# A change to a kernel

A Trainium2 kernel in raw Bass. Each change is traced through the code before it is run; then its result is given, and at the end why.

## The inputs

From the reference program:

~~~python
kernel_name = 'mk_flamingo_gated_d1_seqx_r4_070a16'
~~~

The reference program's inputs, by name, type and shape:

~~~text
x: float32 [16, 112, 256]
ctx_1024: float32 [16, 375, 256]
mask_BxS2_if0: int32 [16, 375]
g_xattn: float32 [1]
g_ffn: float32 [1]
L0_xattn_Wq: float32 [256, 256]
L0_xattn_Wk: float32 [256, 256]
L0_xattn_Wv: float32 [256, 256]
L0_xattn_Wo: float32 [256, 256]
L0_xattn_bo: float32 [256]
L0_ffn_ln_w: float32 [256]
L0_ffn_ln_b: float32 [256]
L0_ffn_router_w: float32 [256, 8]
L0_ffn_gate_w: float32 [8, 256, 512]
L0_ffn_up_w: float32 [8, 256, 512]
L0_ffn_down_w: float32 [8, 512, 256]
L0_ffn_sh_gate: float32 [256, 512]
L0_ffn_sh_up: float32 [256, 512]
L0_ffn_sh_down: float32 [512, 256]
~~~

## The kernel

This version passes the check below. Parts that the changes do not touch are left out, as marked.

~~~python
from contextlib import ExitStack
import concourse.bass as bass
from concourse import mybir
F32 = mybir.dt.float32
BF16 = mybir.dt.bfloat16
I32 = mybir.dt.int32
U32 = mybir.dt.uint32
ALU = mybir.AluOpType
ACT = mybir.ActivationFunctionType
AX = mybir.AxisListType
B, S, D = 16, 112, 256
NK = 375
H, HD = 16, 16
E, FF = 8, 512
EPS = 1e-5
P = 128
T = B * S
KC = D // P
FC = FF // P
KEY_CHUNKS = [(0, 128), (128, 128), (256, NK - 256)]
HH = H // 2
PARTS = 3
K_PARTS = [0, 1, 2, 0, 1, 0]
Q_PARTS = [0, 0, 0, 1, 1, 2]
NPAIR = len(K_PARTS)
ROWS = NPAIR * HD
SHIFT_ROWS = 2
STACK = ROWS + SHIFT_ROWS
VW = HD + 1
HQ = HH * S
NB = 4 * S // 32
G, GB = 4, 4
GT = GB * S
TILES = (T + E * (P - 1)) // P
XROW = D + 1
NOBODY = 1 << 20
def build(nc, x, ctx, g_xattn, g_ffn, Wq, Wk, Wv, Wo, bo, ln_w, ln_b, router_w, gate_w, up_w, down_w,
          sh_gate, sh_up, sh_down, out):
    stack = ExitStack()
    with stack:
        def sem(name):
            return stack.enter_context(nc.semaphore(name))
        def sb(name, shape, dt=F32, scope=stack):
            return scope.enter_context(nc.sbuf_tensor(name, shape, dt))
        def bank(name, n=1):
            return stack.enter_context(nc.psum_tensor(name, [P, n * 512], F32))
        def need(eng, s, count):
            if not (isinstance(count, int) and count <= 0):
# ... lines 49 to 62 stand in the diff
        su = sb("su", [P, KC, FF])
        sd = sb("sd", [P, FC, D])
        rw = sb("rw", [P, KC, E])
# ... lines 66 to 68 left out
        gates = sb("gates", [P, 2])
# ... lines 70 to 77 left out
        negmax = sb("negmax", [S, H])
        mparts = sb("mparts", [S, H, SHIFT_ROWS], BF16)
        lower = sb("lower", [S, S])
        ones = sb("ones", [S, P])
# ... lines 82 to 110 stand in the diff
        scaled = sb("scaled", [P, NB, 32], scope=s1)
# ... lines 112 to 117 stand in the diff
        xe = sb("xe", [S, B, XROW], scope=s2)
        silu = [sb(f"silu{p}", [P, GT], scope=s2) for p in range(2)]
        hT = sb("hT", [P, FC, GT], scope=s2)
# ... lines 121 to 127 left out
        before = sb("before", [S, B + 1, E], scope=s2)
# ... lines 129 to 142 left out
        gact = sb("gact", [P, FF], scope=s2)
        hrow = sb("hrow", [P, FF], scope=s2)
        hrT = sb("hrT", [P, FC, P], scope=s2)
# ... lines 146 to 156 stand in the diff
        w2_in = sem("w2_in")
# ... lines 158 to 175 stand in the diff
        xn_ok, xt_done, xt_ok = sem("xn_ok"), sem("xt_done"), sem("xt_ok")
# ... lines 177 to 184 stand in the diff
        mt_done, mt_ok = sem("mt_done"), sem("mt_ok")
        sc_done, exp_ok, pv_done = sem("sc_done"), sem("exp_ok"), sem("pv_done")
        turned_ok, rec_ok, scaled_ok, att_ok = sem("turned_ok"), sem("rec_ok"), sem("scaled_ok"), sem("att_ok")
        wo_done, x2_ok = sem("wo_done"), sem("x2_ok")
        const_ok, s2_init, s2_fill = sem("const_ok"), sem("s2_init"), sem("s2_fill")
# ... lines 190 to 208 left out
        def stats(ve, first):
# ... lines 210 to 213 left out
            nc.vector.tensor_tensor(tmp[:, cols], me, mo, ALU.subtract).then_inc(lnv, 1)
            nc.vector.tensor_tensor(var[:, cols], ve_, vo, ALU.add).then_inc(lnv, 1)
            ve.wait_ge(lnv, first + 3)
# ... lines 217 to 219 left out
            ve.wait_ge(lnv, first + 6)
            nc.vector.scalar_tensor_tensor(out=var[:, cols], in0=tmp[:, cols], scalar=0.25, in1=var[:, cols],
# ... lines 222 to 227 stand in the diff
                src = ctx[bass.ds(b, 1)]
                sp.dma_start(cin[p][:, 0:2, :], src[:, 0:256, :].rearrange("a (c p) d -> p (a c) d", p=P))\
# ... lines 230 to 290 stand in the diff
                    sp.dma_start(kst[p][row:row + n * HD, hh * HH * NK:(hh + 1) * HH * NK],
                                 src[:, 0:n].rearrange("a t d e k -> (a t d) (e k)")).then_inc(k_in[p][hh], 16)
                    row += n * HD
# ... lines 294 to 312 stand in the diff
                sp.dma_start(out_rows[:, bass.ds(GB * g, GB), :], xall[:, bass.ds(GB * g, GB), :]).then_inc(resid_out, 16)
            def load_rows(t, p):
                need(sp, xst_done, t - 1)
                need(sp, who_ok, t - 1)
                sp.dma_start(xs[p][:, :], xs_dram[bass.ds(t * P, P), :]).then_inc(xs_in[p], 16)
            sp.wait_ge(scat, 16 * B)
# ... lines 319 to 325 left out
        def _(pe):
            def tr(out_, in_, n):
                return nc.tensor.transpose(out_, in_, ident[0:n, 0:n])
# ... lines 329 to 338 left out
            for g in range(4):
                for o in range(KC):
                    mm = tr((b3, b4)[g // 2][:, (g % 2) * D + o * P:(g % 2) * D + (o + 1) * P],
                            woX[:, o, g].rearrange("p j two d -> p (j two d)"), P)
# ... lines 343 to 382 stand in the diff
                    if bb == 0:
                        need(pe, xt_ok, i)
                    for k in range(KC):
# ... lines 386 to 398 left out
                project_q(0, o)
# ... lines 400 to 412 stand in the diff
                need(pe, x2_ok, b - 2 + hh)
                for h in range(HH):
                    hd = hh * HH + h
                    mm = nc.tensor.transpose(b7.bitcast(BF16)[ROWS:STACK, h * S:(h + 1) * S], mparts[:, hd, :],
                                             identb[0:S, 0:S])
                mm.then_inc(mt_done, 1)
            def scores(b, p, hh, c):
                n = 6 * b + 3 * hh + c
# ... lines 421 to 437 stand in the diff
                        for j in range(4):
                            h = 4 * g + j
                            col = (2 * hh + g) * S
                            mm = nc.tensor.matmul(b6[32 * j:32 * j + VW, col:col + S], vst[p][0:n, c, hh * HH + h, :],
                                                  pT[hh][0:n, c, h * S:(h + 1) * S], start=(c == 0), stop=(c == 2))
                mm.then_inc(pv_done, 1)
            def output(b, turns):
                pe.wait_ge(att_ok, b + 1)
                pe.wait_ge(mt_ok, turns)
                for g in range(4):
# ... lines 448 to 487 stand in the diff
                pe.wait_ge(xfb_ok, g + 1)
                need(pe, y_ok, 2 * g - 2)
                for k in range(KC):
# ... lines 491 to 516 left out
            def down(g, last=False):
                pe.wait_ge(h_ok, FC * g + FC)
                for j in range(2):
# ... lines 520 to 524 left out
                    for i in range(2):
                        for f in range(FC):
                            at = (2 * j + i) * S
# ... lines 528 to 616 left out
        def _(act):
            def copy(o, i_, scale=1.0):
                return nc.scalar.activation(o, i_, ACT.Copy, scale=scale)
# ... lines 620 to 628 left out
            copy(wvT[:, :, :].rearrange("p k d -> p (k d)"), b1).then_inc(wT_ok, 1)
            act.wait_ge(wT_done, 3)
            for ko in range(4):
# ... lines 632 to 666 stand in the diff
                act.wait_ge(xt_done, 2 * i + 2)
                copy(xnT[:, :, bass.ds(2 * S * i, 2 * S)], b6[:, 0:4 * S].rearrange("p (k n) -> p k n", k=KC))\
                    .then_inc(xt_ok, 1)
            def q_part(g, o):
                act.wait_ge(qmm, 2 * g + o + 1)
                need(act, q_out[o], 16 * NPAIR * g)
                copy(qp[o][:, 0, :], (b0, b1)[o][:, 0:GT]).then_inc(q1_ok, 1)
# ... lines 674 to 683 left out
            def exps(b, hh, c):
                n = KEY_CHUNKS[c][1]
                act.wait_ge(sc_done, 6 * b + 3 * hh + c + 1)
# ... lines 687 to 708 stand in the diff
                act.wait_ge(q_out[p], 16 * NPAIR * G)
# ... lines 710 to 720 stand in the diff
            def silu_chunk(g, f):
# ... lines 722 to 724 left out
                nc.scalar.activation(silu[f % 2][:, :], (b3, b5)[f % 2][:, 0:GT], ACT.Silu).then_inc(silu_ok, 1)
# ... lines 726 to 751 left out
            tile(TILES - 1, last=True)
        @block.vector
        def _(ve):
# ... lines 755 to 761 stand in the diff
                last = nc.vector.tensor_copy(woX[:, o, :, :, 0, :], wraw[:, 3, o, :].rearrange("p (g j d) -> p g j d", g=4, j=4))
            last.then_inc(wox_ok, 1)
# ... lines 764 to 801 stand in the diff
                need(ve, xt_done, b - 1)
                nc.vector.tensor_scalar(xn[p][:, :], xall[:, bass.ds(b, 1), :].rearrange("p a n -> p (a n)"),
                                        mean[:, bass.ds(b, 1)], rstd[:, bass.ds(b, 1)],
                                        ALU.subtract, ALU.mult).then_inc(xn_ok, 1)
# ... lines 806 to 812 left out
            def q_rest(g, o):
                ve.wait_ge(q1_ok, 2 * g + o + 1)
                need(ve, q3_ok, 2 * g - 1 + o)
                nc.vector.tensor_tensor(qr[o][:, :], (b0, b1)[o][:, 0:GT], qp[o][:, 0, :], ALU.subtract).then_inc(qr_ok, 1)
            for o in range(2):
                q_rest(0, o)
# ... lines 819 to 831 stand in the diff
                ve.wait_ge(red, 16 * b + (hh + 1) * HH)
                need(ve, mt_done, 2 * b + hh - 1)
                nc.vector.tensor_copy(mparts[:, own, 0], negmax[:, own]).then_inc(mp1, 1)
                ve.wait_ge(mp1, 2 * b + hh + 1)
                nc.vector.tensor_tensor(mparts[:, own, 1], negmax[:, own], mparts[:, own, 0], ALU.subtract)\
                    .then_inc(mp_ok, 1)
            def turn_out(b):
                ve.wait_ge(pv_done, 2 * b + 2)
                need(ve, scaled_ok, b)
                nc.vector.transpose(turned[:, :, :].rearrange("p a n -> p (a n)"), b6[:, 0:4 * S]).then_inc(turned_ok, 1)
                ve.wait_ge(turned_ok, b + 1)
                nc.vector.reciprocal(rec[:, :], turned[:, :, HD]).then_inc(rec_ok, 1)
# ... lines 844 to 847 left out
            def add_attention(b):
                ve.wait_ge(wo_done, b + 1)
                xb = xall[:, bass.ds(b, 1), :].rearrange("p a n -> p (a n)")
                nc.vector.scalar_tensor_tensor(out=xb, in0=b7[0:S, 0:D], scalar=tanhs[0:S, 0:1], in1=xb,
# ... lines 852 to 886 stand in the diff
            def normalise(g):
                need(ve, base_ok, g)
                for i in range(GB):
                    b = bass.ds(GB * g + i, 1)
                    nc.vector.tensor_scalar(xn2[:, i, :], xall[:, b, :].rearrange("p a n -> p (a n)"), mean[:, b], rstd[:, b],
                                            ALU.subtract, ALU.mult).then_inc(xn2_ok, 1)
                need(ve, xft_done, 2 * g)
                for i in range(GB):
                    ve.wait_ge(xn2_ok, GB * g + i + 1)
# ... lines 896 to 1039 left out
        def _(pool):
# ... lines 1041 to 1044 left out
            nc.gpsimd.memset(woX[:, :, :, :, :, :], 0.0).then_inc(fill_ok, 1)
            nc.gpsimd.memset(zrow[:, 0:D], 0.0).then_inc(fill_ok, 1)
            nc.gpsimd.memset(zrow[:, D:XROW].bitcast(I32), NOBODY).then_inc(fill_ok, 1)
            nc.gpsimd.memset(mhalf[:, :], -0.5).then_inc(fill_ok, 1)
            nc.gpsimd.memset(ones[:, :], 1.0).then_inc(fill_ok, 1)
            pool.wait_ge(fill_ok, 5)
            nc.gpsimd.affine_select(out=lower[:, :], in_=ones[:, 0:S], compare_op=ALU.is_gt, fill=0.0, base=0,
                                    pattern=[[1, S]], channel_multiplier=-1).then_inc(const_ok, 1)
# ... lines 1053 to 1067 stand in the diff
            pool.wait_ge(rs_ok, 1)
            nc.gpsimd.tensor_tensor(rstd[:, :], tmp[:, :], mhalf[:, :], ALU.pow).then_inc(rs_ok, 1)
            def q_parts(g, o):
                pool.wait_ge(q2_ok, 2 * g + o + 1)
                nc.gpsimd.tensor_tensor(qp[o][:, 2, :], qr[o][:, :], qp[o][:, 1, :], ALU.subtract).then_inc(q3_ok, 1)
            for o in range(2):
                q_parts(0, o)
# ... lines 1075 to 1088 stand in the diff
            pool.wait_ge(tb_ok, 1)
            pool.wait_ge(xn_ok, B)
            nc.gpsimd.tensor_tensor(xall[:, :, :], xall[:, :, :], bo_b[:, None, :].broadcast_to([S, B, D]),
                                    ALU.add).then_inc(xb_ok, 1)
            def scale_out(b):
                pool.wait_ge(rec_ok, b + 1)
# ... lines 1095 to 1103 stand in the diff
                nc.gpsimd.memset(resid[p][:, :], 0.0).then_inc(s2_fill, 1)
# ... lines 1105 to 1176 left out
~~~

## The check

Each version is built for the chip and then run in the instruction-level simulator with its race detector on. The run must end, and the outputs must be finite and agree with the reference within bounds. A version can fail by a data race, a semaphore race, a deadlock, NaN or inf, wrong values, a read of memory that it has not written, or a refusal by the build. The simulator fills memory that was never written with NaN and refuses most reads of bytes that still belong to an earlier tile.

## Change 1, to the kernel above

~~~diff
--- before.py
+++ after.py
@@ -49,14 +49,12 @@
                 eng.wait_ge(s, count)
         k_dram = nc.dram_tensor("k_parts_dram", [B, 2, PARTS, HD, HH, NK], BF16).ap()
         q_dram = nc.dram_tensor("q_parts_dram", [B, 2, NPAIR, HD, HH, S], BF16).ap()
-        v_dram = nc.dram_tensor("v_dram", [B, P, 3 * H * VW], F32).ap()
         xs_dram = nc.dram_tensor("sorted_rows_dram", [TILES * P, XROW], F32).ap()
         resid_dram = nc.dram_tensor("resid_dram", [T, D], F32).ap()
         ident = sb("ident", [P, P])
         identb = sb("identb", [P, P], BF16)
         woT = sb("woT", [P, 4, D])
         xall = sb("xall", [S, B, D])
-        eg = sb("eg", [P, E, KC, FF])
         eu = sb("eu", [P, E, KC, FF])
         ed = sb("ed", [P, E, FC, D])
         sg = sb("sg", [P, KC, FF])
@@ -82,29 +80,26 @@
         iota_e = sb("iota_e", [S, E])
         iota_t = sb("iota_t", [P, TILES])
         start_t = sb("start_t", [P, TILES])
+        s1 = ExitStack()
+        cin = [sb(f"cin{p}", [P, 3, D], scope=s1) for p in range(2)]
+        ctxT = [sb(f"ctxT{p}", [P, KC, NK + 1], scope=s1) for p in range(2)]
+        kp = sb("kp", [P, 2, PARTS, NK], BF16, scope=s1)
+        kr = sb("kr", [P, 2, NK], scope=s1)
+        vst = [sb(f"vst{p}", [P, 3, H, VW], scope=s1) for p in range(2)]
+        wkT = sb("wkT", [P, KC, D], scope=s1)
+        wvT = sb("wvT", [P, KC, D], scope=s1)
+        zrow = sb("zrow", [P, XROW], scope=s1)
+        kst = [sb(f"kst{p}", [STACK, H * NK + 16], BF16, scope=s1) for p in range(2)]
+        qst = [sb(f"qst{p}", [STACK, H * S], BF16, scope=s1) for p in range(2)]
         s0 = ExitStack()
-        cin = [sb(f"cin{p}", [P, 3, D], scope=s0) for p in range(2)]
-        ctxT = [sb(f"ctxT{p}", [P, KC, NK + 1], scope=s0) for p in range(2)]
-        kp = [sb(f"kp{p}", [P, 2, PARTS, NK], BF16, scope=s0) for p in range(2)]
-        kr = [sb(f"kr{p}", [P, 2, NK], scope=s0) for p in range(2)]
-        vg = [sb(f"vg{p}", [P, 3, H, VW], scope=s0) for p in range(2)]
         wqT = sb("wqT", [P, KC, D], scope=s0)
-        wkT = sb("wkT", [P, KC, D], scope=s0)
-        wvT = sb("wvT", [P, KC, D], scope=s0)
-        zrow = sb("zrow", [P, XROW], scope=s0)
-        s0a = ExitStack()
-        wraw = sb("wraw", [P, 4, KC, D], scope=s0a)
-        woX = sb("woX", [P, KC, 4, 4, 2, HD], scope=s0a)
-        s0a.close()
+        wraw = sb("wraw", [P, 4, KC, D], scope=s0)
+        woX = sb("woX", [P, KC, 4, 4, 2, HD], scope=s0)
         xn = [sb(f"xn{p}", [S, D], scope=s0) for p in range(2)]
         xnT = sb("xnT", [P, KC, T], scope=s0)
         qp = [sb(f"qp{p}", [P, PARTS, GT], BF16, scope=s0) for p in range(2)]
         qr = [sb(f"qr{p}", [P, GT], scope=s0) for p in range(2)]
         s0.close()
-        s1 = ExitStack()
-        kst = [sb(f"kst{p}", [STACK, H * NK + 16], BF16, scope=s1) for p in range(2)]
-        qst = [sb(f"qst{p}", [STACK, H * S], BF16, scope=s1) for p in range(2)]
-        vst = [sb(f"vst{p}", [P, 3, H, VW], scope=s1) for p in range(2)]
         pT = [sb(f"pT{hh}", [P, 3, HQ], scope=s1) for hh in range(2)]
         turned = sb("turned", [P, NB, 32], scope=s1)
         rec = sb("rec", [P, NB], scope=s1)
@@ -112,6 +107,7 @@
         att = sb("att", [P, 4 * S], scope=s1)
         s1.close()
         s2 = ExitStack()
+        eg = sb("eg", [P, E, KC, FF], scope=s2)
         xn2 = sb("xn2", [S, GB, D], scope=s2)
         xf = sb("xf", [S, GB, D], scope=s2)
         xfT = sb("xfT", [P, KC, T], scope=s2)
@@ -146,11 +142,10 @@
         resid = [sb(f"resid{p}", [P, D], scope=s2) for p in range(2)]
         orow = [sb(f"orow{p}", [P, D], scope=s2) for p in range(2)]
         s2.close()
-        pair = [bank("pairA", 2), bank("pairB", 2)]
-        single = [bank(f"single{n}") for n in range(4)]
-        b0, b1 = pair[0][:, 0:512], pair[0][:, 512:1024]
-        b2, b3 = pair[1][:, 0:512], pair[1][:, 512:1024]
-        b4, b5, b6, b7 = (s[:, :] for s in single)
+        pair = bank("pair", 2)
+        single = [bank(f"single{n}") for n in range(2, 8)]
+        b0, b1 = pair[:, 0:512], pair[:, 512:1024]
+        b2, b3, b4, b5, b6, b7 = (s[:, :] for s in single)
         ident_z, ident_ok, identb_ok = sem("ident_z"), sem("ident_ok"), sem("identb_ok")
         fill_ok = sem("fill_ok")
         w_in = sem("w_in")
@@ -158,18 +153,10 @@
         x_in, small_in, sh_in = sem("x_in"), sem("small_in"), sem("sh_in")
         exp_in = sem("exp_in")
         zero_out = sem("zero_out")
-        ones_v = sem("ones_v")
+        ones_v, turn_base = sem("ones_v"), sem("turn_base")
         wox_ok = sem("wox_ok")
         wT_done, wT_ok = sem("wT_done"), sem("wT_ok")
         woT_done, woT_ok = sem("woT_done"), sem("woT_ok")
-        cin_in = [sem(f"cin_in{p}") for p in range(2)]
-        ct_done = sem("ct_done")
-        ct_a, ct_v = sem("ct_a"), sem("ct_v")
-        kmm, vmm = sem("kmm"), sem("vmm")
-        k1_ok, kr_ok, k2_ok, k3_ok = sem("k1_ok"), sem("kr_ok"), sem("k2_ok"), sem("k3_ok")
-        v_a, v_v = sem("v_a"), sem("v_v")
-        k_out = [sem(f"k_out{p}") for p in range(2)]
-        v_out = [sem(f"v_out{p}") for p in range(2)]
         st_ok = sem("st_ok")
         lnv = sem("lnv")
         rs_ok = sem("rs_ok")
@@ -177,8 +164,14 @@
         qmm, q1_ok, qr_ok, q2_ok, q3_ok = sem("qmm"), sem("q1_ok"), sem("qr_ok"), sem("q2_ok"), sem("q3_ok")
         q_out = [sem(f"q_out{p}") for p in range(2)]
         tanh_ok, tb_ok, xb_ok = sem("tanh_ok"), sem("tb_ok"), sem("xb_ok")
+        cin_in = [sem(f"cin_in{p}") for p in range(2)]
+        ct_done = sem("ct_done")
+        ct_a, ct_v = sem("ct_a"), sem("ct_v")
+        kmm, vmm = sem("kmm"), sem("vmm")
+        k1_ok, kr_ok, k2_ok, k3_ok = sem("k1_ok"), sem("kr_ok"), sem("k2_ok"), sem("k3_ok")
+        v_a, v_v = sem("v_a"), sem("v_v")
+        k_out = [sem(f"k_out{o}") for o in range(2)]
         k_in = [[sem(f"k_in{p}{hh}") for hh in range(2)] for p in range(2)]
-        v_in = [sem(f"v_in{p}") for p in range(2)]
         ones_k = sem("ones_k")
         smax, red = sem("smax"), sem("red")
         mp1, mp_ok = sem("mp1"), sem("mp_ok")
@@ -222,6 +215,8 @@
                                            op0=ALU.mult, op1=ALU.add).then_inc(lnv, 1)
         STATS_STEPS = 7
         block = stack.enter_context(nc.Block())
+        def exists(b):
+            return not isinstance(b, int) or b < B
         @block.sync
         def _(sp):
             def load_ctx(b, p):
@@ -230,61 +225,29 @@
                     .then_inc(cin_in[p], 16)
                 sp.dma_start(cin[p][0:NK - 256, 2, :], src[:, 256:NK, :].rearrange("a p d -> (a p) d"))\
                     .then_inc(cin_in[p], 16)
+            def load_ctx_after(b, p):
+                sp.wait_ge(ct_done, 2 * b - 2)
+                load_ctx(b, p)
             def weight(dst, w):
                 return sp.dma_start(dst, w.rearrange("(k p) d -> p k d", p=P))
             weight(wraw[:, 0], Wk).then_inc(w_in, 16)
+            load_ctx(0, 0)
             weight(wraw[:, 1], Wv).then_inc(w_in, 16)
-            load_ctx(0, 0)
+            sp.dma_start(xall[:, :, :], x.rearrange("b s d -> s b d")).then_inc(x_in, 16)
             load_ctx(1, 1)
             weight(wraw[:, 2], Wq).then_inc(w2_in, 16)
             weight(wraw[:, 3], Wo).then_inc(w2_in, 16)
-            sp.dma_start(xall[:, :, :], x.rearrange("b s d -> s b d")).then_inc(x_in, 16)
             for dst, src in ((bo_b, bo), (lnw, ln_w), (lnb, ln_b)):
                 sp.dma_start(dst[:, :], src.rearrange("(a d) -> a d", a=1).broadcast_to([S, D])).then_inc(small_in, 16)
-            sp.dma_start(gates[:, 0:1], g_xattn.rearrange("(a d) -> a d", a=1).broadcast_to([P, 1]))\
-                .then_inc(small_in, 16)
-            sp.dma_start(gates[:, 1:2], g_ffn.rearrange("(a d) -> a d", a=1).broadcast_to([P, 1]))\
-                .then_inc(small_in, 16)
-            sp.wait_ge(fill_ok, 3)
-            for t in range(TILES):
-                sp.dma_start(xs_dram[t * P:(t + 1) * P, :], zrow[:, :]).then_inc(zero_out, 16)
-            def store_and_load(b, p, i, load):
-                sp.wait_ge(k3_ok, b + 1)
-                sp.dma_start(k_dram[bass.ds(b, 1)].rearrange("a h t d e k -> (d e) (a h t) k"),
-                             kp[p][:, :, :, :].rearrange("p h t k -> p (h t) k")).then_inc(k_out[p], 16)
-                sp.wait_ge(v_a, b + 1)
-                sp.wait_ge(v_v, b + 1)
-                sp.dma_start(v_dram[bass.ds(b, 1)].rearrange("a p n -> (a p) n"),
-                             vg[p][:, :, :, :].rearrange("p c h w -> p (c h w)")).then_inc(v_out[p], 16)
-                if load:
-                    sp.wait_ge(ct_done, 2 * b + 2)
-                    load_ctx(b + 2, p)
-            with sp.Fori(0, B // 2 - 1) as i:
-                for p in range(2):
-                    store_and_load(2 * i + p, p, i, True)
-                for dst, w in ((eg, gate_w), (eu, up_w), (ed, down_w)):
-                    sp.dma_start(dst[:, bass.ds(i, 1), :, :],
-                                 w[bass.ds(i, 1)].rearrange("e (k p) f -> p e k f", p=P)).then_inc(exp_in, 16)
-            for b in (B - 2, B - 1):
-                store_and_load(b, b % 2, B // 2 - 1, False)
-            for dst, w in ((eg, gate_w), (eu, up_w), (ed, down_w)):
-                sp.dma_start(dst[:, E - 1], w[E - 1].rearrange("(k p) f -> p k f", p=P)).then_inc(exp_in, 16)
-            for dst, w in ((sg, sh_gate), (su, sh_up), (sd, sh_down), (rw, router_w)):
-                weight(dst[:, :, :], w).then_inc(sh_in, 16)
-            with sp.Fori(0, G) as g:
-                for o in range(2):
-                    sp.wait_ge(q3_ok, 2 * g + o + 1)
-                    for j, part in enumerate(Q_PARTS):
-                        dst = q_dram[bass.ds(GB * g, GB), o, j].rearrange("b d e q -> (d e) b q")
-                        sp.dma_start(dst, qp[o][:, part, :].rearrange("p (b q) -> p b q", q=S))\
-                            .then_inc(q_out[o], 16)
-            for p in range(2):
-                sp.wait_ge(k_out[p], 16 * B // 2)
-                sp.wait_ge(v_out[p], 16 * B // 2)
-                sp.wait_ge(q_out[p], 16 * NPAIR * G)
-            sp.wait_ge(zero_out, 16 * TILES)
-            def load_kq(b, p, hh):
+            for n, gate in enumerate((g_xattn, g_ffn)):
+                sp.dma_start(gates[:, n:n + 1], gate.rearrange("(a d) -> a d", a=1).broadcast_to([P, 1])).then_inc(small_in, 16)
+            def store_keys(b, o):
+                sp.wait_ge(k3_ok, 2 * b + o + 1)
+                sp.dma_start(k_dram[bass.ds(b, 1), o].rearrange("a t d e k -> (d e) (a t) k"), kp[:, o, :, :])\
+                    .then_inc(k_out[o], 16)
+            def load_stack(b, p, hh):
                 need(sp, sc_done, 6 * b - 12 + 3 * hh + 3)
+                sp.wait_ge(k_out[hh], 16 * b + 16)
                 src = k_dram[bass.ds(b, 1), hh]
                 row = 0
                 for n in (3, 2, 1):
@@ -294,19 +257,57 @@
                 sp.dma_start(qst[p][0:ROWS, hh * HQ:(hh + 1) * HQ],
                              q_dram[bass.ds(b, 1), hh].rearrange("a t d e q -> (a t d) (e q)"))\
                     .then_inc(k_in[p][hh], 16)
-            def load_v(b, p):
-                need(sp, pv_done, 2 * b - 2)
-                sp.dma_start(vst[p][:, :, :, :].rearrange("p c h w -> p (c h w)"),
-                             v_dram[bass.ds(b, 1)].rearrange("a p n -> (a p) n")).then_inc(v_in[p], 16)
-            def load_batch(b, p):
-                load_kq(b, p, 0)
-                load_kq(b, p, 1)
-                load_v(b, p)
-            load_batch(0, 0)
-            load_batch(1, 1)
-            with sp.Fori(1, B // 2) as i:
-                load_batch(2 * i, 0)
-                load_batch(2 * i + 1, 1)
+            store_keys(0, 0)
+            store_keys(0, 1)
+            load_ctx_after(2, 0)
+            for g in range(G):
+                for o in range(2):
+                    sp.wait_ge(q3_ok, 2 * g + o + 1)
+                    for j, part in enumerate(Q_PARTS):
+                        dst = q_dram[GB * g:GB * g + GB, o, j].rearrange("b d e q -> (d e) b q")
+                        sp.dma_start(dst, qp[o][:, part, :].rearrange("p (b q) -> p b q", q=S)).then_inc(q_out[o], 16)
+                if g == 0:
+                    store_keys(1, 0)
+                    store_keys(1, 1)
+                    load_ctx_after(3, 1)
+            for o in range(2):
+                sp.wait_ge(q_out[o], 16 * NPAIR * G)
+            for hh in range(2):
+                load_stack(0, 0, hh)
+            for hh in range(2):
+                load_stack(1, 1, hh)
+            sp.wait_ge(fill_ok, 3)
+            with sp.Fori(0, TILES) as t:
+                sp.dma_start(xs_dram[bass.ds(t * P, P), :], zrow[:, :]).then_inc(zero_out, 16)
+            def batch(b, p):
+                if exists(b + 2):
+                    store_keys(b + 2, 0)
+                    store_keys(b + 2, 1)
+                    load_stack(b + 2, p, 0)
+                    load_stack(b + 2, p, 1)
+                if exists(b + 4):
+                    load_ctx_after(b + 4, p)
+            def expert(e):
+                for dst, w in ((eu, up_w), (ed, down_w)):
+                    sp.dma_start(dst[:, bass.ds(e, 1), :, :],
+                                 w[bass.ds(e, 1)].rearrange("e (k p) f -> p e k f", p=P)).then_inc(exp_in, 16)
+            batch(0, 0)
+            batch(1, 1)
+            with sp.Fori(1, B // 2 - 2) as i:
+                batch(2 * i, 0)
+                expert(i - 1)
+                batch(2 * i + 1, 1)
+            for b in range(B - 4, B):
+                batch(b, b % 2)
+            for e in range(B // 2 - 3, E):
+                expert(e)
+            for dst, w in ((sg, sh_gate), (su, sh_up), (sd, sh_down), (rw, router_w)):
+                weight(dst[:, :, :], w).then_inc(sh_in, 16)
+            sp.wait_ge(x2_ok, B)
+            sp.wait_ge(zero_out, 16 * TILES)
+            with sp.Fori(0, E) as e:
+                sp.dma_start(eg[:, bass.ds(e, 1), :, :],
+                             gate_w[bass.ds(e, 1)].rearrange("e (k p) f -> p e k f", p=P)).then_inc(exp_in, 16)
             out_rows = resid_dram.rearrange("(b s) d -> s b d", s=S)
             with sp.Fori(0, G) as g:
                 sp.wait_ge(y_ok, 2 * g + 2)
@@ -343,40 +344,44 @@
             mm.then_inc(woT_done, 1)
             pe.wait_ge(wT_ok, 3)
             pe.wait_ge(woT_ok, 2)
-            def turn_ctx(b, p, i):
-                pe.wait_ge(cin_in[p], 32 * i + 32)
-                for k in range(KC):
-                    need(pe, (ct_a, ct_v)[k], b)
-                    for c, (k0, n) in enumerate(KEY_CHUNKS):
-                        mm = tr((b0, b1)[k][:, k0:k0 + n], cin[p][0:n, c, k * P:(k + 1) * P], n)
-                    mm.then_inc(ct_done, 1)
-            def project(b, p):
+            def turn_ctx(b, p, i, k):
+                if k == 0:
+                    pe.wait_ge(cin_in[p], 32 * i + 32)
+                need(pe, (v_a, v_v)[k], min(b, 1) if isinstance(b, int) and b < 3 else b - 1)
+                for c, (k0, n) in enumerate(KEY_CHUNKS):
+                    mm = tr((b4, b5)[k][:, k0:k0 + n], cin[p][0:n, c, k * P:(k + 1) * P], n)
+                mm.then_inc(ct_done, 1)
+            def project_k(b, p, o):
                 pe.wait_ge(ct_a, b + 1)
                 pe.wait_ge(ct_v, b + 1)
-                for o in range(2):
-                    need(pe, kr_ok, 2 * b - 2 + o + 1)
+                need(pe, kr_ok, 2 * b - 2 + o + 1)
+                for k in range(KC):
+                    mm = nc.tensor.matmul((b4, b5)[o][:, 0:NK], wkT[:, k, o * P:(o + 1) * P], ctxT[p][:, k, 0:NK],
+                                          start=(k == 0), stop=(k == KC - 1))
+                mm.then_inc(kmm, 1)
+            def project_v(b, p, chunks, keys):
+                o = chunks[0] // 2
+                need(pe, kr_ok, keys)
+                for c in chunks:
+                    k0, n = KEY_CHUNKS[c]
                     for k in range(KC):
-                        mm = nc.tensor.matmul((b2, b3)[o][:, 0:NK], wkT[:, k, o * P:(o + 1) * P], ctxT[p][:, k, 0:NK],
-                                              start=(k == 0), stop=(k == KC - 1))
-                    mm.then_inc(kmm, 1)
-                need(pe, v_a, b)
-                need(pe, v_v, b)
-                for c, (k0, n) in enumerate(KEY_CHUNKS):
-                    for k in range(KC):
-                        mm = nc.tensor.matmul((b4, b5)[c // 2][0:n, (c % 2) * D:(c % 2 + 1) * D],
+                        mm = nc.tensor.matmul((b4, b5)[o][0:n, (c % 2) * D:(c % 2 + 1) * D],
                                               ctxT[p][:, k, k0:k0 + n], wvT[:, k, :],
                                               start=(k == 0), stop=(k == KC - 1))
-                    if c > 0:
-                        mm.then_inc(vmm, 1)
-            turn_ctx(0, 0, 0)
-            turn_ctx(1, 1, 0)
-            project(0, 0)
-            with pe.Fori(1, B // 2) as i:
-                turn_ctx(2 * i, 0, i)
-                project(2 * i - 1, 1)
-                turn_ctx(2 * i + 1, 1, i)
-                project(2 * i, 0)
-            project(B - 1, 1)
+                mm.then_inc(vmm, 1)
+            for k in range(KC):
+                turn_ctx(0, 0, 0, k)
+            for o in range(2):
+                project_k(0, 0, o)
+            for o, chunks in enumerate(((0, 1), (2,))):
+                project_v(0, 0, chunks, 1 + o)
+            for k in range(KC):
+                turn_ctx(1, 1, 0, k)
+            for o in range(2):
+                project_k(1, 1, o)
+            for k in range(KC):
+                need(pe, kr_ok, 3 + k)
+                turn_ctx(2, 0, 1, k)
             def turn_x(i):
                 for bb in range(2):
                     pe.wait_ge(xn_ok, 2 * i + bb + 1)
@@ -400,13 +405,13 @@
             with pe.Fori(1, G) as g:
                 for o in range(2):
                     project_q(g, o)
-            def max_scores(b, p, hh, heads):
+            def max_scores(b, p, heads):
                 for h in heads:
-                    n = 16 * b + hh * HH + h
-                    need(pe, red, n - 1)
-                    hd = hh * HH + h
-                    nc.tensor.matmul((b4, b5)[h % 2][0:S, 0:NK], qst[p][0:ROWS, hd * S:(hd + 1) * S],
-                                     kst[p][0:ROWS, hd * NK:(hd + 1) * NK], start=True, stop=True).then_inc(smax, 1)
+                    if h % HH == 0:
+                        pe.wait_ge(k_in[p][h // HH], 32 * (b - p) + 64)
+                    need(pe, red, 16 * b + h - 1)
+                    nc.tensor.matmul((b2, b3)[h % 2][0:S, 0:NK], qst[p][0:ROWS, h * S:(h + 1) * S],
+                                     kst[p][0:ROWS, h * NK:(h + 1) * NK], start=True, stop=True).then_inc(smax, 1)
             def turn_max(b, p, hh):
                 pe.wait_ge(mp_ok, 2 * b + hh + 1)
                 need(pe, mt_ok, 2 * b + hh)
@@ -421,17 +426,18 @@
                 k0 = KEY_CHUNKS[c][0]
                 if c == 0:
                     pe.wait_ge(mt_ok, 2 * b + hh + 1)
-                need(pe, exp_ok, n - 1)
+                need(pe, exp_ok, n)
                 for h in range(HH):
                     hd = hh * HH + h
                     at = (h // 4) * 512 + (h % 4) * S
-                    mm = nc.tensor.matmul(pair[(3 * hh + c) % 2][:, at:at + S], kst[p][:, hd * NK + k0:hd * NK + k0 + P],
+                    mm = nc.tensor.matmul(pair[:, at:at + S], kst[p][:, hd * NK + k0:hd * NK + k0 + P],
                                           qst[p][:, hd * S:(hd + 1) * S], start=True, stop=True)
                 mm.then_inc(sc_done, 1)
             def values(b, p, hh):
                 pe.wait_ge(exp_ok, 6 * b + 3 * hh + 3)
                 if hh == 0:
-                    pe.wait_ge(v_in[p], 8 * (b - p) + 16)
+                    pe.wait_ge(v_a, b + 1)
+                    pe.wait_ge(v_v, b + 1)
                     need(pe, turned_ok, b)
                 for g in range(2):
                     for c, (_, n) in enumerate(KEY_CHUNKS):
@@ -448,40 +454,55 @@
                     mm = nc.tensor.matmul(b7[0:S, 0:D], att[:, g * S:(g + 1) * S], woT[:, g, :],
                                           start=(g == 0), stop=(g == 3))
                 mm.then_inc(wo_done, 1)
-            def loaded(b, p, hh):
-                pe.wait_ge(k_in[p][hh], 32 * (b - p) + 64)
-            HEADS = [(0, 1, 2), (3, 4, 5), (6, 7)]
-            def batch(b, p, first=False, last=False):
-                for hh in range(2):
-                    for c in range(3):
-                        scores(b, p, hh, c)
-                        if not last:
-                            if c == 0:
-                                loaded(b + 1, 1 - p, hh)
-                            max_scores(b + 1, 1 - p, hh, HEADS[c])
-                        if c == 0 and hh == 0:
-                            turn_max(b, p, 1)
-                        if c == 0 and hh == 1 and not last:
-                            turn_max(b + 1, 1 - p, 0)
-                    if hh == 0 and not first:
-                        values(b - 1, 1 - p, 1)
-                    if hh == 1:
-                        values(b, p, 0)
-                        if not first:
-                            output(b - 1, 2 * b + 2 if last else 2 * b + 3)
+            def batch(b, p, i, first=False):
+                nxt = exists(b + 1)
+                keys = 2 * b + 5 if exists(b + 2) else 2 * B - 1
+                scores(b, p, 0, 0)
+                if nxt:
+                    max_scores(b + 1, 1 - p, (0, 1, 2))
+                turn_max(b, p, 1)
+                if not first:
+                    values(b - 1, 1 - p, 1)
+                if exists(b + 2):
+                    project_k(b + 2, p, 0)
+                scores(b, p, 0, 1)
+                if nxt:
+                    max_scores(b + 1, 1 - p, (3, 4, 5))
+                if exists(b + 2):
+                    project_k(b + 2, p, 1)
+                scores(b, p, 0, 2)
+                if nxt:
+                    max_scores(b + 1, 1 - p, (6, 7))
+                    project_v(b + 1, 1 - p, (0, 1), keys)
+                scores(b, p, 1, 0)
+                if nxt:
+                    max_scores(b + 1, 1 - p, (8, 9, 10))
+                    turn_max(b + 1, 1 - p, 0)
+                    project_v(b + 1, 1 - p, (2,), keys + 1)
+                scores(b, p, 1, 1)
+                if nxt:
+                    max_scores(b + 1, 1 - p, (11, 12, 13))
+                values(b, p, 0)
+                if exists(b + 3):
+                    turn_ctx(b + 3, 1 - p, i + 1 + p, 0)
+                scores(b, p, 1, 2)
+                if nxt:
+                    max_scores(b + 1, 1 - p, (14, 15))
+                if exists(b + 3):
+                    turn_ctx(b + 3, 1 - p, i + 1 + p, 1)
+                if not first:
+                    output(b - 1, 2 * b + 3 if nxt else 2 * B)
             pe.wait_ge(ones_k, 4)
-            for hh in range(2):
-                loaded(0, 0, hh)
-                max_scores(0, 0, hh, range(HH))
-                if hh == 0:
-                    turn_max(0, 0, 0)
-            batch(0, 0, first=True)
-            batch(1, 1)
-            with pe.Fori(1, B // 2 - 1) as i:
-                batch(2 * i, 0)
-                batch(2 * i + 1, 1)
-            batch(B - 2, 0)
-            batch(B - 1, 1, last=True)
+            pe.wait_ge(turn_base, 1)
+            max_scores(0, 0, range(HH))
+            turn_max(0, 0, 0)
+            batch(0, 0, 0, first=True)
+            batch(1, 1, 0)
+            with pe.Fori(1, B // 2 - 2) as i:
+                batch(2 * i, 0, i)
+                batch(2 * i + 1, 1, i)
+            for b in range(B - 4, B):
+                batch(b, b % 2, b // 2)
             values(B - 1, 1, 1)
             output(B - 1, 2 * B)
             def turn_xf(g):
@@ -632,35 +653,34 @@
                 o_, i_ = by_dim(wqT, b2)
                 mm = copy(o_[:, ko], i_[:, ko], scale=HD ** -0.5)
             mm.then_inc(wT_ok, 1)
-            def ctx_batch(b, p):
+            def put_ctx(b, p):
                 act.wait_ge(ct_done, 2 * b + 1)
                 need(act, vmm, 2 * b - 2)
-                copy(ctxT[p][:, 0, 0:NK], b0[:, 0:NK]).then_inc(ct_a, 1)
-            def parts_batch(b, p, i):
-                need(act, k_out[p], 16 * i)
-                for o in range(2):
-                    act.wait_ge(kmm, 2 * b + o + 1)
-                    copy(kp[p][:, o, 0, :], (b2, b3)[o][:, 0:NK]).then_inc(k1_ok, 1)
+                copy(ctxT[p][:, 0, 0:NK], b4[:, 0:NK]).then_inc(ct_a, 1)
+            def first_part(b, o):
+                act.wait_ge(kmm, 2 * b + o + 1)
+                need(act, k_out[o], 16 * b)
+                copy(kp[:, o, 0, :], (b4, b5)[o][:, 0:NK]).then_inc(k1_ok, 1)
+            def second_part(b, o):
+                act.wait_ge(kr_ok, 2 * b + o + 1)
+                copy(kp[:, o, 1, :], kr[:, o, :]).then_inc(k2_ok, 1)
+            def put_values(b, p):
                 act.wait_ge(vmm, 2 * b + 1)
-                need(act, v_out[p], 16 * i)
-                if isinstance(b, int) and b == 0:
-                    act.wait_ge(ones_v, 2)
-                copy(vg[p][:, 0:2, :, 0:HD], b4.rearrange("p (c h d) -> p c h d", c=2, h=H)).then_inc(v_a, 1)
-                act.wait_ge(kr_ok, 2 * b + 2)
-                copy(kp[p][:, :, 1, :], kr[p][:, :, :]).then_inc(k2_ok, 1)
-            ctx_batch(0, 0)
-            ctx_batch(1, 1)
-            parts_batch(0, 0, 0)
-            ctx_batch(2, 0)
-            parts_batch(1, 1, 0)
-            with act.Fori(1, B // 2 - 1) as i:
-                ctx_batch(2 * i + 1, 1)
-                parts_batch(2 * i, 0, i)
-                ctx_batch(2 * i + 2, 0)
-                parts_batch(2 * i + 1, 1, i)
-            ctx_batch(B - 1, 1)
-            parts_batch(B - 2, 0, B // 2 - 1)
-            parts_batch(B - 1, 1, B // 2 - 1)
+                need(act, pv_done, 2 * b - 2)
+                copy(vst[p][:, 0:2, :, 0:HD], b4.rearrange("p (c h d) -> p c h d", c=2, h=H)).then_inc(v_a, 1)
+            put_ctx(0, 0)
+            for o in range(2):
+                first_part(0, o)
+            act.wait_ge(ones_v, 2)
+            put_values(0, 0)
+            for o in range(2):
+                second_part(0, o)
+            put_ctx(1, 1)
+            for o in range(2):
+                first_part(1, o)
+            for o in range(2):
+                second_part(1, o)
+            put_ctx(2, 0)
             act.wait_ge(small_in, 80)
             nc.scalar.activation(tanhs[:, :], gates[:, :], ACT.Tanh).then_inc(tanh_ok, 1)
             with act.Fori(0, B // 2) as i:
@@ -687,22 +707,34 @@
                 if c == 0:
                     need(act, pv_done, 2 * b - 1 + hh)
                 nc.scalar.activation(pT[hh][0:n, c, :].rearrange("p (a n) -> p a n", a=2),
-                                     pair[(3 * hh + c) % 2][0:n, :].rearrange("p (a n) -> p a n", a=2)[:, :, 0:4 * S],
+                                     pair[0:n, :].rearrange("p (a n) -> p a n", a=2)[:, :, 0:4 * S],
                                      ACT.Exp).then_inc(exp_ok, 1)
             def put_max(b, p, hh):
                 act.wait_ge(mt_done, 2 * b + hh + 1)
                 need(act, sc_done, 6 * b - 12 + 3 * hh + 3)
                 copy(qst[p][ROWS:STACK, hh * HQ:(hh + 1) * HQ], b7.bitcast(BF16)[ROWS:STACK, 0:HQ])\
                     .then_inc(mt_ok, 1)
-            def batch(b, p, last=False):
+            def batch(b, p):
+                nxt = exists(b + 1)
                 exps(b, 0, 0)
                 put_max(b, p, 1)
+                if exists(b + 2):
+                    first_part(b + 2, 0)
                 exps(b, 0, 1)
+                if exists(b + 2):
+                    second_part(b + 2, 0)
+                    first_part(b + 2, 1)
                 exps(b, 0, 2)
+                if exists(b + 2):
+                    second_part(b + 2, 1)
+                if nxt:
+                    put_values(b + 1, 1 - p)
                 exps(b, 1, 0)
-                if not last:
+                if nxt:
                     put_max(b + 1, 1 - p, 0)
                 exps(b, 1, 1)
+                if exists(b + 3):
+                    put_ctx(b + 3, 1 - p)
                 exps(b, 1, 2)
             act.wait_ge(q3_ok, 2 * G)
             for p in range(2):
@@ -710,11 +742,11 @@
             put_max(0, 0, 0)
             batch(0, 0)
             batch(1, 1)
-            with act.Fori(1, B // 2 - 1) as i:
+            with act.Fori(1, B // 2 - 2) as i:
                 batch(2 * i, 0)
                 batch(2 * i + 1, 1)
-            batch(B - 2, 0)
-            batch(B - 1, 1, last=True)
+            for b in range(B - 4, B):
+                batch(b, b % 2)
             def put_xf(g):
                 act.wait_ge(xft_done, 2 * g + 1)
                 copy(xfT[:, 0, bass.ds(GT * g, GT)], b0[:, 0:GT]).then_inc(xft_a, 1)
@@ -755,7 +787,7 @@
             ve.wait_ge(ident_ok, 1)
             nc.vector.tensor_copy(identb[:, :], ident[:, :]).then_inc(identb_ok, 1)
             for p in range(2):
-                nc.vector.memset(vg[p][:, :, :, :], 1.0).then_inc(ones_v, 1)
+                nc.vector.memset(vst[p][:, :, :, :], 1.0).then_inc(ones_v, 1)
             ve.wait_ge(w2_in, 32)
             ve.wait_ge(fill_ok, 3)
             for o in range(KC):
@@ -764,38 +796,34 @@
             ve.wait_ge(woT_done, 1)
             for n in range(2):
                 nc.vector.tensor_copy(woT[:, 2 * n:2 * n + 2, :].rearrange("p g d -> p (g d)"), (b3, b4)[n]).then_inc(woT_ok, 1)
-            def ctx_batch(b, p):
+            def put_ctx(b, p):
                 ve.wait_ge(ct_done, 2 * b + 2)
                 need(ve, vmm, 2 * b - 2)
-                nc.vector.tensor_copy(ctxT[p][:, 1, 0:NK], b1[:, 0:NK]).then_inc(ct_v, 1)
-            def parts_batch(b, p, i):
-                for o in range(2):
-                    ve.wait_ge(k1_ok, 2 * b + o + 1)
-                    if o == 0:
-                        need(ve, k3_ok, b - 1)
-                    nc.vector.tensor_tensor(kr[p][:, o, :], (b2, b3)[o][:, 0:NK], kp[p][:, o, 0, :], ALU.subtract)\
-                        .then_inc(kr_ok, 1)
+                nc.vector.tensor_copy(ctxT[p][:, 1, 0:NK], b5[:, 0:NK]).then_inc(ct_v, 1)
+            def rest(b, o):
+                ve.wait_ge(k1_ok, 2 * b + o + 1)
+                need(ve, k3_ok, 2 * b - 1 + o)
+                nc.vector.tensor_tensor(kr[:, o, :], (b4, b5)[o][:, 0:NK], kp[:, o, 0, :], ALU.subtract).then_inc(kr_ok, 1)
+            def put_values(b, p):
                 ve.wait_ge(vmm, 2 * b + 2)
-                need(ve, v_out[p], 16 * i)
+                need(ve, pv_done, 2 * b - 2)
                 n = KEY_CHUNKS[2][1]
-                nc.vector.tensor_copy(vg[p][0:n, 2, :, 0:HD], b5[0:n, 0:D].rearrange("p (h d) -> p h d", h=H)).then_inc(v_v, 1)
+                nc.vector.tensor_copy(vst[p][0:n, 2, :, 0:HD], b5[0:n, 0:D].rearrange("p (h d) -> p h d", h=H)).then_inc(v_v, 1)
+            def statistics(b):
                 nc.vector.bn_stats(st[:, bass.ds(b, 1), :].rearrange("p a n -> p (a n)"),
                                    xall[:, bass.ds(b, 1), :].rearrange("p a n -> p (a n)")).then_inc(st_ok, 1)
-            ctx_batch(0, 0)
-            ctx_batch(1, 1)
+            put_ctx(0, 0)
+            for o in range(2):
+                rest(0, o)
+            ve.wait_ge(ones_v, 2)
+            put_values(0, 0)
+            put_ctx(1, 1)
+            for o in range(2):
+                rest(1, o)
+            put_ctx(2, 0)
             ve.wait_ge(x_in, 16)
-            ve.wait_ge(ones_v, 2)
-            parts_batch(0, 0, 0)
-            ctx_batch(2, 0)
-            parts_batch(1, 1, 0)
-            with ve.Fori(1, B // 2 - 1) as i:
-                ctx_batch(2 * i + 1, 1)
-                parts_batch(2 * i, 0, i)
-                ctx_batch(2 * i + 2, 0)
-                parts_batch(2 * i + 1, 1, i)
-            ctx_batch(B - 1, 1)
-            parts_batch(B - 2, 0, B // 2 - 1)
-            parts_batch(B - 1, 1, B // 2 - 1)
+            for b in range(B):
+                statistics(b)
             ve.wait_ge(st_ok, B)
             stats(ve, 0)
             def norm_x(b, p):
@@ -819,13 +847,12 @@
             with ve.Fori(1, G) as g:
                 for o in range(2):
                     q_rest(g, o)
-            def maxima(b, hh, heads=range(HH)):
+            def maxima(b, heads):
                 for h in heads:
-                    ve.wait_ge(smax, 16 * b + hh * HH + h + 1)
-                    if h == 0:
-                        need(ve, mp_ok, 2 * b + hh)
-                    hd = hh * HH + h
-                    nc.vector.tensor_reduce(negmax[:, hd:hd + 1], (b4, b5)[h % 2][0:S, 0:NK], AX.X, ALU.max,
+                    ve.wait_ge(smax, 16 * b + h + 1)
+                    if h % HH == 0:
+                        need(ve, mp_ok, 2 * b - 1 + h // HH)
+                    nc.vector.tensor_reduce(negmax[:, h:h + 1], (b2, b3)[h % 2][0:S, 0:NK], AX.X, ALU.max,
                                             negate=True).then_inc(red, 1)
             def split_max(b, hh):
                 own = slice(hh * HH, (hh + 1) * HH)
@@ -852,35 +879,44 @@
                                                op0=ALU.mult, op1=ALU.add).then_inc(x2_ok, 1)
                 ve.wait_ge(x2_ok, b + 1)
                 nc.vector.bn_stats(st[:, bass.ds(b, 1), :].rearrange("p a n -> p (a n)"), xb).then_inc(st_ok, 1)
-            def batch(b, first=False, last=False):
-                if not last:
-                    maxima(b + 1, 0)
+            def batch(b, p, first=False):
+                nxt = exists(b + 1)
+                if nxt:
+                    maxima(b + 1, (0, 1, 2))
+                if not first:
+                    turn_out(b - 1)
+                if exists(b + 2):
+                    rest(b + 2, 0)
+                if nxt:
+                    maxima(b + 1, (3, 4, 5))
+                if exists(b + 2):
+                    rest(b + 2, 1)
+                if nxt:
+                    maxima(b + 1, (6, 7))
                     split_max(b + 1, 0)
                 if not first:
-                    turn_out(b - 1)
-                if not last:
-                    maxima(b + 1, 1, range(4))
-                if not first:
                     turn_back(b - 1)
-                if not last:
-                    maxima(b + 1, 1, range(4, HH))
+                if nxt:
+                    maxima(b + 1, (8, 9, 10))
+                    put_values(b + 1, 1 - p)
+                    maxima(b + 1, (11, 12, 13, 14, 15))
                     split_max(b + 1, 1)
+                if exists(b + 3):
+                    put_ctx(b + 3, 1 - p)
                 if not first:
                     add_attention(b - 1)
-            nc.vector.memset(b6, 0.0).then_inc(ones_v, 1)
-            ve.wait_ge(ones_v, 3)
-            maxima(0, 0)
+            nc.vector.memset(b6, 0.0).then_inc(turn_base, 1)
+            maxima(0, range(HH))
             split_max(0, 0)
-            maxima(0, 1)
             split_max(0, 1)
             ve.wait_ge(xb_ok, 1)
-            batch(0, first=True)
-            batch(1)
-            with ve.Fori(1, B // 2 - 1) as i:
-                batch(2 * i)
-                batch(2 * i + 1)
-            batch(B - 2)
-            batch(B - 1, last=True)
+            batch(0, 0, first=True)
+            batch(1, 1)
+            with ve.Fori(1, B // 2 - 2) as i:
+                batch(2 * i, 0)
+                batch(2 * i + 1, 1)
+            for b in range(B - 4, B):
+                batch(b, b % 2)
             turn_out(B - 1)
             turn_back(B - 1)
             add_attention(B - 1)
@@ -1053,15 +1089,18 @@
             for dst, first, step, n in ((iota_e, E, 1, E), (iota_t, 0, 1, TILES), (start_t, 0, P, TILES)):
                 nc.gpsimd.iota(dst[:, :], pattern=[[step, n]], base=first, channel_multiplier=0,
                                allow_small_or_imprecise_dtypes=True).then_inc(const_ok, 1)
-            def parts_batch(b, p, i):
-                pool.wait_ge(k2_ok, b + 1)
-                nc.gpsimd.tensor_tensor(kp[p][:, :, 2, :], kr[p][:, :, :], kp[p][:, :, 1, :], ALU.subtract)\
-                    .then_inc(k3_ok, 1)
-            parts_batch(0, 0, 0)
-            parts_batch(1, 1, 0)
-            with pool.Fori(1, B // 2) as i:
-                parts_batch(2 * i, 0, i)
-                parts_batch(2 * i + 1, 1, i)
+            pool.wait_ge(const_ok, 4)
+            for p in range(2):
+                need(pool, ones_k, 2 * p)
+                nc.gpsimd.memset(kst[p][ROWS:STACK, :], 1.0).then_inc(ones_k, 1)
+                nc.gpsimd.memset(kst[p][0:ROWS, H * NK:H * NK + 16], 0.0).then_inc(ones_k, 1)
+            pool.wait_ge(ones_k, 4)
+            def third_part(b, o):
+                pool.wait_ge(k2_ok, 2 * b + o + 1)
+                nc.gpsimd.tensor_tensor(kp[:, o, 2, :], kr[:, o, :], kp[:, o, 1, :], ALU.subtract).then_inc(k3_ok, 1)
+            for b in range(2):
+                for o in range(2):
+                    third_part(b, o)
             pool.wait_ge(lnv, STATS_STEPS)
             pool.wait_ge(fill_ok, 4)
             nc.gpsimd.tensor_scalar(tmp[:, :], var[:, :], EPS, 1.0, ALU.add, ALU.mult).then_inc(rs_ok, 1)
@@ -1075,14 +1114,6 @@
             with pool.Fori(1, G) as g:
                 for o in range(2):
                     q_parts(g, o)
-            for p in range(2):
-                pool.wait_ge(q_out[p], 16 * NPAIR * G)
-                pool.wait_ge(k_out[p], 16 * B // 2)
-                pool.wait_ge(v_out[p], 16 * B // 2)
-            pool.wait_ge(zero_out, 16 * TILES)
-            for p in range(2):
-                nc.gpsimd.memset(kst[p][ROWS:STACK, :], 1.0).then_inc(ones_k, 1)
-                nc.gpsimd.memset(kst[p][0:ROWS, H * NK:H * NK + 16], 0.0).then_inc(ones_k, 1)
             pool.wait_ge(ones_k, 4)
             pool.wait_ge(tanh_ok, 1)
             nc.gpsimd.tensor_scalar(bo_b[:, :], bo_b[:, :], tanhs[0:S, 0:1], 0.0, ALU.mult, ALU.add).then_inc(tb_ok, 1)
@@ -1095,9 +1126,20 @@
                 need(pool, att_ok, b)
                 nc.gpsimd.tensor_tensor(scaled[:, :, :], turned[:, :, :], rec[:, :, None].broadcast_to([P, NB, 32]),
                                         ALU.mult).then_inc(scaled_ok, 1)
-            scale_out(0)
-            with pool.Fori(1, B) as b:
-                scale_out(b)
+            def batch(b):
+                if exists(b + 2):
+                    third_part(b + 2, 0)
+                scale_out(b - 1)
+                if exists(b + 2):
+                    third_part(b + 2, 1)
+            for o in range(2):
+                third_part(2, o)
+            batch(1)
+            with pool.Fori(2, B - 2) as b:
+                batch(b)
+            for b in (B - 2, B - 1):
+                batch(b)
+            scale_out(B - 1)
             pool.wait_ge(x2_ok, B)
             nc.gpsimd.iota(xe[:, :, D].bitcast(I32), pattern=[[S, B]], base=0, channel_multiplier=1).then_inc(s2_fill, 1)
             for p in range(2):
~~~

### Trace

1. Hunks in order.
- DRAM and SBUF names: `v_dram` goes. `eg` moves into `s2`.
- Scopes: `s1` opens before `s0` and holds cin, ctxT, single kp/kr, vst, wkT, wvT, zrow, kst, qst. `s0` sits above these, and pT, turned, scaled and att reuse its space.
- PSUM: one pair (b0, b1), then b2 to b7.
- Semaphores: v_in and v_out go, `turn_base` is new, k_out is per half `o`.
- SP: keys are stored and stacked inside the batch loop. Zero rows go out later, gate weights last.
- PE: context turning and K/V projection move into batches on b4/b5. Maxima move to b2/b3.
- ACT, DVE, Pool: the matching pieces. Pool loses its waits on q_out, k_out, v_out and zero_out.

2. Space.
- Lower `s1` part: cin 6144, ctxT 6016, kp 4500, kr 3000, vst 6528, wkT and wvT 4096, zrow 1028, kst 24064, qst 7168. Sum 62544.
- `s0` adds wqT 2048, wraw 8192, woX 4096, xn 2048, xnT 14336, qp 5376, qr 3584. Sum 39680, top 102224.
- The old `s0` stage was 66204 plus eg 32768, so 98972. Growth over that `s0` stage is 3252 bytes.
- Printed permanent buffers come to roughly 100 KB and the small ones to some 5 KB, giving about 207 KB against about 212,800 bytes. Some declarations are left out, so the total is not exact, but no overflow shows.

3. Does pT land on live `s0` data? Its 21504 bytes cover wqT, wraw, woX, xn and the start of xnT. ACT writes pT only after `act.wait_ge(q_out[p], 16 * NPAIR * G)`, and those stores follow every q projection. turned, scaled and att follow pv_done, hence exps. Closed.

4. Prologue on b4/b5.
- PE turns context 0. `put_ctx(0,0)` on ACT and DVE gives ct_a = ct_v = 1, and `project_k(0)` needs both.
- `project_v(0)` waits kr_ok 1, then 2. `turn_ctx(1)` waits v_a or v_v ≥ 1.
- `project_k(1)` writes again. `turn_ctx(2)` adds `need(pe, kr_ok, 3 + k)`, which is `rest(1,k)`.
- Its input needs `load_ctx_after(2,0)`: ct_done ≥ 2, true after context 0.
- ACT's `first_part(1,o)` needs k_out[o] ≥ 16, from `store_keys(0,o)`. Pool issues third_part 0 and 1 before its rstd work. No circle.

5. Middle trip, b = 4, p = 0, i = 2.
- `project_k(6,0)` waits ct_a 7, ct_v 7. ACT's first_part gives k1_ok 13, `rest(6,0)` gives kr_ok 13.
- keys = 2*4+5 = 13 guards `project_v(5,(0,1))` on b4. keys + 1 = 14 guards b5.
- `turn_ctx(7,1,3,k)` waits v_a/v_v ≥ 6, which is `put_values(5)`. Its cin_in index 3 is 7 // 2. For p = 1, b = 5: i + 2 = 4 = 8 // 2.
- `put_ctx(7)` needs vmm 12, which is project_v through 5. ctxT[1] is free exactly then.

6. Tail, where turn_ctx stops. In batch(14), `project_v(15,(0,1))` waits only kr_ok 31. Is `put_values(14)` on ACT finished reading b4? PE's `scores(14,0,0)` waits exp_ok ≥ 84, which includes exps(13,1,2), behind put_values(14) in ACT's queue. For b5, `max_scores(15, ...)` waits red ≥ 239 and beyond, and DVE places put_values(14) before heads 11 to 15 of batch 14. The Trainium skill calls both queues strict FIFO. The missing v_a/v_v wait is covered.

7. kp, kr and k_dram. `first_part(6,0)` waits k_out[0] ≥ 96, which is stores 0 to 5. `rest(6,0)` waits k3_ok 11, which is `third_part(5,0)`; half 1 waits 12. `load_stack(6,0,0)` waits sc_done 27 and k_out[0] ≥ 112. k_in grows by 64 per load, and `32 * (b - p) + 64` at b = 6 is 256, four loads. Full counts only.

8. Scores read 128 columns in the last chunk, so head 7 runs from column 2881 to 3009, into half 1. All of batch b's max_scores ran earlier and waited k_in of both halves, and half 1 is reloaded only after sc_done + 6. Head 15 meets the zero pad, whose memset precedes `ones_k` 4. Closed.

9. Maxima and b7. `maxima` waits mp_ok 2b-1 for half 0 and 2b for half 1, matching split_max of b-1. `turn_max(b+1,0)` needs x2_ok b-1, and `output(b-1)` waits mt_ok 2b+3, the turn just issued. At b = 15 it waits 30. b2/b3 alternate with `need(pe, red, 16 * b + h - 1)`.

10. Circles between engines inside a batch?
- ACT: exps00, put_max needs turn_max, issued before scores01. first_part(b+2,0) needs project_k, also before scores01.
- ACT's second_part(b+2,1) before put_values needs DVE's rest(b+2,1), after maxima 3 to 5, which PE issued.
- PE's turn_ctx(b+3,0) precedes scores12, and ACT's put_ctx precedes exps12.
- Pool's third_part(b+2,0) needs k2_ok 2b+5, available before scale_out(b-1) and DVE's turn_back. It runs 2 to 13 dynamically, then 14 and 15, then scale_out(15).
- SP's load_stack(b+1,1) needs sc_done 6b, PE's previous batch. No cycle.

11. vst. `put_values(b+1)` needs pv_done 2b, so values(b-1,1) is done. values(b) waits v_a and v_v. The ones column comes from the memset behind ones_v 2. b6's memset is now under turn_base, which PE waits for.

12. eg covers bytes 0 to 32768 of the old `s1`: cin through zrow and the start of kst0. SP waits `x2_ok, B` and `zero_out, 16 * TILES`. Stores of kp were waited by k_out. exp_in totals 5 + 3 experts times 32, plus 8 times 16, equal to the former 384. The readers are left out.

13. Removed Pool wait on zero_out. The zero DMAs write xs_dram, and a later scatter (`sp.wait_ge(scat, 16 * B)`) writes rows there. Which wait orders the two? SP still waits for zero_out, but before the eg loads, and no printed line carries that to the scatter's issuer. Queue order alone would not serve, since DMAs complete unordered by the Trainium skill's DMA page. Whether the scatter has its own zero_out wait lies in lines 1105-1176, left out. A real risk, not an established fault.

14. Weighing. Banks, slots and counts agree at first, middle and last trips, including the tail. The riskiest new access in print is project_v(15) over b4/b5, closed by `need(pe, exp_ok, n)` and `need(pe, red, 16 * b + h - 1)`. What remains is the order of zero rows against the scatter, a possible DRAM race. The forecast is a pass, with a race as the leading alternative.

Verdict before the run: it passes the check (chance of passing: 66 in 100).

### Result

The version deadlocked.

~~~text
DeadlockException: Deadlock detected!
simulate(): machine quiescent with 19 timeline(s) still parked — deadlock:
  core 0 I-174: parked on SemWait { wait: SyncWait { sync_type: semaphore, id: 144, ant_name: Some("k3_ok"), wait_mode: sem_ge_imm, wait_value: Some(5), wait_reg: None }, receive_overhead_ns: 0 }
  core 0 I-3264: parked on SemWait { wait: SyncWait { sync_type: semaphore, id: 158, ant_name: Some("mt_done"), wait_mode: sem_ge_imm, wait_value: Some(2), wait_reg: None }, receive_overhead_ns: 8 }
  core 0 I-3863: parked on SemWait { wait: SyncWait { sync_type: semaphore, id: 155, ant_name: Some("red"), wait_mode: sem_ge_imm, wait_value: Some(16), wait_reg: None }, receive_overhead_ns: 7 }
  core 0 I-5068: parked on SemWait { wait: SyncWait { sync_type: semaphore, id: 143, ant_name: Some("k2_ok"), wait_mode: sem_ge_imm, wait_value: Some(5), wait_reg: None }, receive_overhead_ns: 35 }
[cut]
~~~

## Trying a fix

DVE is the timeline at `red` 16: `split_max(0, 1)` waits for 16*0 + 2*8. The change's `maxima(0, range(HH))` reduces eight heads, so `red` stays at 8; `max_scores(0, 0, range(HH))` likewise computes eight. HH is 8, H is 16, and both functions now take batch-wide head numbers. `turn_max(0, 0, 1)` is never issued, so ACT waits for `mt_done` 2, Pool for `k2_ok` 5 and SP for `k3_ok` 5. The list is cut; PE's likely entry is `red` 15, from `max_scores(1, ...)`. Both producers need all H heads; lowering the wait would leave half the maxima unwritten. Later batches list heads 0 to 15. Separately, the deleted Pool wait on `zero_out` likely ordered the zero rows before the scatter, so it returns after the attention.

~~~diff
--- before.py
+++ after.py
@@ -495,5 +495,5 @@
             pe.wait_ge(ones_k, 4)
             pe.wait_ge(turn_base, 1)
-            max_scores(0, 0, range(HH))
+            max_scores(0, 0, range(H))
             turn_max(0, 0, 0)
             batch(0, 0, 0, first=True)
@@ -907,5 +907,5 @@
                     add_attention(b - 1)
             nc.vector.memset(b6, 0.0).then_inc(turn_base, 1)
-            maxima(0, range(HH))
+            maxima(0, range(H))
             split_max(0, 0)
             split_max(0, 1)
@@ -1142,4 +1142,5 @@
             scale_out(B - 1)
             pool.wait_ge(x2_ok, B)
+            pool.wait_ge(zero_out, 16 * TILES)
             nc.gpsimd.iota(xe[:, :, D].bitcast(I32), pattern=[[S, B]], base=0, channel_multiplier=1).then_inc(s2_fill, 1)
             for p in range(2):
~~~

`red` reaches 16, both halves of batch 0 are split, and batch 1's first maximum finds its count of 15. Head 8 waits for the second half's stack, already loaded without any batch-loop progress. The added Pool wait cannot close a circle, since SP issues the zero rows before its batches. Nothing beyond batch 0 has run yet: a race over b4 or b5 in the tail, or a fault in left-out lines, may still show. A pass is more likely. Chance of passing: 74 in 100.

The patched version passed the check.

The run confirms that sixteen heads in both calls end the hang; the patched version was not run on a chip. The `zero_out` wait guesses at left-out lines. In print, the deleted Pool wait stood before the `kst` memsets, when `s1` reused the space of `zrow`. So the patch may add more order than needed: Pool's work after the attention now waits for every zero-row store. No other printed call needs mending.

## Why change 1 failed

The deciding rule, from the code, is that a wait for a count needs that many increments that can be made without that wait having passed. Before the change `range(HH)` was safe in the prologue, because `hh * HH + h` was added inside and both halves were called. No increment is missing only in the simulator, so a chip would hang too (not run).

The trace in hindsight. Step 9 recounted `maxima` with a general b and never ran batch 0's prologue. Step 4 ran the prologue only for b4/b5, and step 10 looked for circles only inside a batch, taking a full `red` on entry for granted. Eight heads against `ve.wait_ge(red, 16 * b + (hh + 1) * HH)` with b = 0, hh = 1 could be counted before the run.

Step 8's "All of batch b's max_scores ran earlier" is false for b = 0, where heads 8 to 15 never ran. Step 14's claim that the counts agree at the first trip falls with it.

Step 13's suspected race between zero rows and the scatter is neither confirmed nor refuted by the two runs shown here. The failing run stopped in batch 0, before the attention ended, and the patched version adds a `zero_out` wait, so its pass does not test the order without that wait. Whether left-out lines already order the two is not shown.

To carry over. When a helper's argument changes from a per-half index to an absolute one, expand every call, prologue included, and compare the count of each wait with the increments that can come before it.
